# Graph attention layer with mixture-of-experts feed-forward and channel mixing

A Trainium2 kernel in raw Bass, and a series of changes to it. Each change is traced through the code, then its result is given.

The kernel keeps all node features in the SBUF buffer `X` and updates them by a graph attention stage, a gated expert stage, a linear graph stage and a channel-mixing stage. The vector engine builds one-hot edge matrices per window, the tensor engine sums their products in PSUM, the scalar engine copies each window into the two-slot `dump`, and the sync engine stores it to `graph_rows`. Each later stage normalises token tiles in `norm`, with gpsimd computing `rstd` by `pow`, then transposes them and multiplies them on the tensor engine. Every order between engines is an explicit semaphore count; many counters are preloaded with the number of free slots, and `Seq` counts same-engine waits, also across loop trips through `enter` and `leave`.

## The inputs

The reference program's inputs, by name, type and shape:

~~~text
x: float32 [1250, 1024]
src: int32 [40000]
dst: int32 [40000]
edge_weight: float32 [40000]
L0_gnn_W: float32 [1024, 1024]
L0_gnn_a: float32 [1, 2048]
L0_ffn_Wg: float32 [8, 1024]
L0_ffn_W1: float32 [8, 512, 1024]
L0_ffn_b1: float32 [8, 512]
L0_ffn_Wo: float32 [1024, 256]
L0_ffn_bo: float32 [1024]
L1_gnn_bias: float32 [1024]
L1_ffn_W_r: float32 [1024, 1024]
L1_ffn_W_k: float32 [1024, 1024]
L1_ffn_W_v: float32 [1024, 1024]
L1_ffn_mu_r: float32 [1024]
L1_ffn_mu_k: float32 [1024]
~~~

## The kernel

This version passes the check below. Parts that the changes do not touch are left out, as marked.

~~~python
from contextlib import ExitStack
import numpy as np
import concourse.bass as bass
from concourse import mybir
ALU = mybir.AluOpType
ACT = mybir.ActivationFunctionType
AX = mybir.AxisListType
F32 = mybir.dt.float32
F16 = mybir.dt.float16
BF16 = mybir.dt.bfloat16
I32 = mybir.dt.int32
P = 128
BANK = 512
LN_EPS = 1e-5
ROWSUM_EPS = 1e-5
TOPK_EPS = 1e-9
NEG_SLOPE = 0.1
FLT_MAX = 3.4028234e38
RING = 2
OH_RING = 4
def rows_bc(ap, shape):
    return ap.to_broadcast(shape)
def gnn_ffn_kernel(nc, x, src_cols, dst_cols, dst_rows, ew_cols, w0, a, wg_t, w1_t, b1, wo_t, bo, bias,
                   wr_t, wk_t, wv_t, mu_r, mu_k, out):
    N, D = x.shape
    T = -(-N // P)
    LAST = N - (T - 1) * P
    NP = T * P
    KD = D // P
    EP, NCH = src_cols.shape
    NST, EST = dst_rows.shape
    CPS = NCH // NST
    WIN = P // 4
    NWIN = NP // WIN
    HALF = NST // 2
    NE, _, H2 = w1_t.shape
    HID = H2 // 2
    KH = HID // P
    HW = D + 2
    EC = HW // 3
    SRC_CUTS = [(c, min(c + BANK, N)) for c in range(0, N, BANK)]
    assert T % 2 == 0 and HW % 3 == 0 and EC <= BANK and CPS * NST == NCH and NE == 8
    with ExitStack() as ctx:
        def sb(name, shape, dt=F32):
            return ctx.enter_context(nc.sbuf_tensor(name, shape, dt))
        def sem(name):
            return ctx.enter_context(nc.semaphore(name))
        ps = ctx.enter_context(nc.psum_tensor("ps", [P, 8, BANK], F32))
        X = sb("X", [P, T, D])
# ... lines 50 to 69 left out
        OH = g1[:, 0:OH_RING * CPS * N].rearrange("p (r c n) -> p r c n", r=OH_RING, c=CPS)
        o = OH_RING * CPS * N
        ST = g1[:, o:o + OH_RING * CPS * P].rearrange("p (r c n) -> p r c n", r=OH_RING, c=CPS)
# ... lines 73 to 75 left out
        WP = g1[:, o:o + 4 * NCH].rearrange("p (c q) -> p c q", q=4)
# ... lines 77 to 99 left out
        rng_i = a2[:, o + 5 * NST + 9:o + 5 * NST + 13].bitcast(I32)
        lower = a2[:, o + 5 * NST + 13:o + 5 * NST + 13 + NWIN]
        o += 5 * NST + 13 + NWIN
        assert o <= KD * D
        o = 0
        ET = a2[:, o:o + 2 * T * P].rearrange("p (r k n) -> p r k n", r=2, k=T)
        o += 2 * T * P
        CT = a2[:, o:o + 2 * T * P].rearrange("p (r k n) -> p r k n", r=2, k=T)
# ... lines 108 to 116 left out
        G = a0[:, 0:T * HID].rearrange("p (t n) -> p t n", t=T)
# ... lines 118 to 120 left out
        SG = a0[:, o:o + 2 * HID].rearrange("p (r n) -> p r n", r=2)
        TM = a0[:, o + 2 * HID:o + 4 * HID].rearrange("p (r n) -> p r n", r=2)
        o += 4 * HID
        GT = a0[:, o:o + 2 * HID].rearrange("p (r k n) -> p r k n", r=2, k=KH)
# ... lines 125 to 133 left out
        wt2 = hreg[:, 0:KD * D].rearrange("p (k d) -> p k d", k=KD)
        bias_bc = hreg[:, KD * D:(KD + 1) * D]
        Wr, Wk, Wv = w_view(a0), w_view(a1), w_view(hreg)
        xr = a2[:, 0:2 * D].rearrange("p (r k n) -> p r k n", r=2, k=KD)
        xk = a2[:, 2 * D:4 * D].rearrange("p (r k n) -> p r k n", r=2, k=KD)
        xd = a2[:, 4 * D:5 * D].rearrange("p (k n) -> p k n", k=KD)
        kact = a2[:, 5 * D:6 * D]
        kT = a2[:, 6 * D:7 * D].rearrange("p (k n) -> p k n", k=KD)
        rg = a2[:, 7 * D:8 * D]
        rv = hreg[:, KD * D:(KD + 1) * D]
        mu = sb("mu", [P, 2, KD])
        graph_rows = nc.dram_tensor("graph_rows", (4, NP, N), F32, kind="Internal").ap()
        ranges = nc.dram_tensor("ranges", (NWIN, 3), I32, kind="Internal").ap()
        ld_edges, ld_rows, ld_x, ld_w0, ld_a = (sem(s) for s in ("ld_edges", "ld_rows", "ld_x", "ld_w0", "ld_a"))
        ld_small, ld_wo, ld_bo, ld_wt, ld_wt2, ld_bias = (sem(s) for s in (
            "ld_small", "ld_wo", "ld_bo", "ld_wt", "ld_wt2", "ld_bias"))
        ld_w1 = [sem("ld_w1_0"), sem("ld_w1_1")]
        ld_ct = [sem("ld_ct_0"), sem("ld_ct_1")]
        ld_wr, ld_wk, ld_wv = sem("ld_wr"), sem("ld_wk"), sem("ld_wv")
        consts = sem("consts")
        pool_seq, dve_seq, act_seq = sem("pool_seq"), sem("dve_seq"), sem("act_seq")
        mxmn_ready, mxmn_bcast = sem("mxmn_ready"), sem("mxmn_bcast")
        cnt_ready, cnt_sum, rng_ready, rng_stored = sem("cnt_ready"), sem("cnt_sum"), sem("rng_ready"), sem("rng_stored")
        oh_ready, oh_used = sem("oh_ready"), sem("oh_used")
        win_done, win_copied = sem("win_done"), sem("win_copied")
        dump_stored = [sem("dump_stored_0"), sem("dump_stored_1")]
        var_ready, rstd_ready = sem("var_ready"), sem("rstd_ready")
        xn_ready, xn_used, xT_ready = sem("xn_ready"), sem("xn_used"), sem("xT_ready")
        h_acc, h_copied = sem("h_acc"), sem("h_copied")
# ... lines 163 to 169 left out
        wt_ready, n_acc, n_taken = sem("wt_ready"), sem("n_acc"), sem("n_taken")
        mix_ready, r_acc, r_gate, k_acc, k_act = (sem(s) for s in ("mix_ready", "r_acc", "r_gate", "k_acc", "k_act"))
        kt_acc, kt_ready, v_acc, v_taken, stored = (sem(s) for s in ("kt_acc", "kt_ready", "v_acc", "v_taken", "stored"))
        last_x = sem("last_x")
        def free(n):
            return n + 1
        def done(n, depth=RING):
            return n + 1 + depth
        class Seq:
            def __init__(self, eng, s):
                self.eng, self.s, self.base, self.k = eng, s, 0, 0
            def then(self, ins):
                self.inc(ins)
                self.eng.wait_ge(self.s, self.base + self.k)
            def inc(self, ins):
                ins.then_inc(self.s, 1)
                self.k += 1
            def enter(self, i, per):
                self.start, self.base, self.k, self.per = self.base + self.k, self.base + self.k + per * i, 0, per
            def leave(self, trips):
                assert self.k == self.per, self.k
                self.base, self.k = self.start + self.per * trips, 0
        H0, F0, N0, R0 = 0, T, 2 * T, 3 * T
        block = ctx.enter_context(nc.Block())
        @block.sync
        def _(sp):
            sp.dma_start(src_i[0:EP, :], src_cols).then_inc(ld_edges, 16)
            sp.dma_start(dst_i[0:EP, :], dst_cols).then_inc(ld_edges, 16)
            sp.dma_start(ew_f[0:EP, :], ew_cols).then_inc(ld_edges, 16)
            sp.dma_start(dsr_i[0:HALF, :, :], dst_rows.rearrange("(a p) e -> p a e", a=2)).then_inc(ld_rows, 16)
            sp.wait_ge(consts, 1)
            for t in range(T - 1):
                sp.dma_start(X[:, t, :], x[t * P:(t + 1) * P, :]).then_inc(ld_x, 16)
            sp.dma_start(X[0:LAST, T - 1, :], x[(T - 1) * P:N, :]).then_inc(ld_x, 16)
            sp.dma_start(w_view(a0), w0.rearrange("(k p) d -> p k d", p=P)).then_inc(ld_w0, 16)
            sp.dma_start(wg[:, :, :], wg_t.rearrange("(k p) e -> p k e", p=P)).then_inc(ld_small, 16)
            sp.dma_start(mu[:, 0, :], mu_r).then_inc(ld_small, 16)
            sp.dma_start(mu[:, 1, :], mu_k).then_inc(ld_small, 16)
            sp.wait_ge(rng_ready, 1)
            sp.dma_start(ranges, rng_i[0:NWIN, 0:3]).then_inc(rng_stored, 16)
            with sp.Fori(0, NWIN // 2) as i:
                for b in range(2):
                    at = sp.snap(2 * WIN * i + b * WIN)
                    sp.wait_ge(win_copied, done(2 * i + b))
                    sp.dma_start(graph_rows[:, bass.ds(at, WIN), :], dump[:, b, :]).then_inc(dump_stored[b], 16)
            sp.wait_ge(win_done, NWIN)
            for m in range(2):
                sp.dma_start(avec[:, m, :], a[0:1, m * D:(m + 1) * D].to_broadcast([P, D])).then_inc(ld_a, 16)
            for b in range(2):
                sp.wait_ge(dump_stored[b], 16 * (NWIN // 2))
            def load_counts(s, b, width):
                sp.dma_start(CT[:, b, :, 0:width], graph_rows[0].rearrange("(k p) n -> p k n", p=P)[:, :, s]
                             ).then_inc(ld_ct[b], 16)
            load_counts(slice(0, P), 0, P)
            load_counts(slice(P, 2 * P), 1, P)
            with sp.Fori(0, T // 2 - 2) as i:
                for b in range(2):
                    at = sp.snap(2 * P * i + (2 + b) * P)
                    sp.wait_ge(et_ready, 2 * i + b + 1)
                    load_counts(bass.ds(at, P), b, P)
            sp.wait_ge(et_ready, T - 3)
            load_counts(slice((T - 2) * P, (T - 1) * P), 0, P)
# ... lines 232 to 239 left out
            with sp.Fori(0, NE // 2 - 1) as i:
                for b in range(2):
                    e = sp.snap(2 * i + 2 + b)
                    sp.wait_ge(up_acc, T * (2 * i + b + 1))
                    sp.dma_start(W1[:, b, :, :], w1_t[bass.ds(e, 1)].rearrange("a (k p) n -> p (a k) n", p=P)
                                 ).then_inc(ld_w1[b], 16)
            sp.wait_ge(up_acc, T * NE)
# ... lines 247 to 262 left out
            with sp.Fori(0, T - 1) as t:
                at = sp.snap(t * P)
                sp.wait_ge(last_x, t + 1)
                sp.dma_start(out[bass.ds(at, P), :], X[:, bass.ds(t, 1), :].rearrange("p a d -> p (a d)")
                             ).then_inc(stored, 16)
            sp.wait_ge(last_x, T)
            sp.dma_start(out[(T - 1) * P:N, :], X[0:LAST, T - 1, :]).then_inc(stored, 16)
            sp.wait_ge(stored, 16 * T)
        @block.gpsimd
        def _(pool):
            seq = Seq(pool, pool_seq)
            pl = nc.gpsimd
            first = (LAST // 32) * 32
            pl.memset(X[first:P, T - 1, :], 0.0).then_inc(consts, 1)
            pool.wait_ge(consts, 1)
            seq.then(pl.memset(ident[:, :], 0.0))
            pl.affine_select(out=ident[:, :], in_=ident[:, :], compare_op=ALU.not_equal, fill=1.0, base=0,
                             pattern=[[-1, P]], channel_multiplier=1).then_inc(pool_seq, 1)
            pl.iota(iota_s[:, :], [[1, NP]], base=0, channel_multiplier=0,
                    allow_small_or_imprecise_dtypes=True).then_inc(pool_seq, 1)
            pl.iota(steps[:, 0, :], [[-1, NST]], base=NST, channel_multiplier=0,
                    allow_small_or_imprecise_dtypes=True).then_inc(pool_seq, 1)
            pl.iota(steps[:, 1, :], [[1, NST]], base=1, channel_multiplier=0,
                    allow_small_or_imprecise_dtypes=True).then_inc(pool_seq, 1)
            pl.iota(win_lo, [[0, 1]], base=0, channel_multiplier=WIN,
                    allow_small_or_imprecise_dtypes=True).then_inc(pool_seq, 1)
            pl.iota(rev[:, :], [[-1, NE]], base=NE, channel_multiplier=0,
                    allow_small_or_imprecise_dtypes=True).then_inc(pool_seq, 1)
            seq.then(pl.memset(lower[:, :], 1.0))
            seq.k += 6
            pool.wait_ge(pool_seq, 8)
            seq.then(pl.affine_select(out=lower[:, :], in_=lower[:, :], compare_op=ALU.is_gt, fill=0.0, base=0,
                                      pattern=[[1, NWIN]], channel_multiplier=-1))
            pl.memset(ones_row[:, :], 1.0).then_inc(pool_seq, 1)
            pl.memset(neg_half[:, :], -0.5).then_inc(pool_seq, 1)
            pl.memset(zeros[:, :], 0.0).then_inc(pool_seq, 1)
            pl.memset(xT[:, 0, :, 0:1], 0.0).then_inc(pool_seq, 1)
            pool.wait_ge(pool_seq, 13)
            pool.sem_inc(consts, 1)
            with pool.Fori(0, 4 * T) as n:
                pool.wait_ge(var_ready, n + 1)
                pl.tensor_tensor(rstd[:, :], var_eps[:, :], neg_half[:, :], ALU.pow).then_inc(rstd_ready, 1)
        @block.scalar
        def _(act):
            sc = nc.scalar
            act.sem_inc(win_copied, 2)
            act.sem_inc(xT_ready, 1)
            act.sem_inc(h_copied, RING)
            act.sem_inc(r_gate, 1)
            act.sem_inc(k_act, 1)
            def copy_xT(n, b, dst=None, taken=None, value=0):
                act.wait_ge(xn_used, done(n))
                if taken is not None:
                    act.wait_ge(taken, value)
                sc.copy(xT[:, b, :, 1:P + 1] if dst is None else dst,
                        ps[:, 6:8, :].rearrange("p a (k n) -> p (a k) n", n=P)).then_inc(xT_ready, 1)
            with act.Fori(0, NWIN // 2) as i:
                for b in range(2):
                    act.wait_ge(win_done, 2 * i + b + 1)
                    act.wait_ge(dump_stored[b], 16 * i)
                    src = ps[:, 3 * b:3 * b + 3, :].rearrange("p a n -> p (a n)")[:, 0:N]
                    sc.copy(dump[:, b, :], src).then_inc(win_copied, 1)
            def copy_h(t, b):
                act.wait_ge(h_acc, done(t))
                sc.copy(h[:, bass.ds(t, 1), 0:D].rearrange("p a d -> p (a d)"),
                        ps[:, 2 * b:2 * b + 2, :].rearrange("p a n -> p (a n)")).then_inc(h_copied, 1)
# ... lines 329 to 337 left out
            act.wait_ge(al_acc, 1)
            sc.copy(al_row[:, :], ps[:, 0:3, :].rearrange("p a n -> p (a n)")[:, 0:NP]).then_inc(al_ready, 1)
            def exp_scores(s, b):
                act.wait_ge(z_ready, s + 1)
                sc.activation(ET[:, b, :, :], ET[:, b, :, :], ACT.Exp, scale=-1.0).then_inc(exp_ready, 1)
            def exp_elu(s):
                act.wait_ge(neg_ready, s + 1)
                sc.activation(hm, hm, ACT.Exp).then_inc(elu_exp, 1)
# ... lines 346 to 372 left out
            def gates(t):
                act.wait_ge(r_acc, t + 1)
                act.wait_ge(v_taken, t + 1)
                sc.activation(rg, ps[:, 0:2, :].rearrange("p a n -> p (a n)"), ACT.Sigmoid).then_inc(r_gate, 1)
            def squares(t):
                act.wait_ge(k_acc, done(t))
                act.wait_ge(kt_acc, t + 1)
                sc.activation(kact, ps[:, 2:4, :].rearrange("p a n -> p (a n)"), ACT.Relu).then_inc(act_seq, 1)
                act.wait_ge(act_seq, t + 1)
                sc.activation(kact, kact, ACT.Square).then_inc(k_act, 1)
            def copy_kT(t):
                act.wait_ge(kt_acc, t + 2)
                act.wait_ge(v_acc, t + 1)
                sc.copy(kT, ps[:, 4:6, :].rearrange("p a (k n) -> p (a k) n", n=P)).then_inc(kt_ready, 1)
# ... lines 387 to 401 left out
        def _(dve):
# ... lines 403 to 408 left out
            dve.wait_ge(mxmn_ready, 2)
            dve.wait_ge(consts, 2)
            for m in range(2):
                for c in range(2):
                    v.tensor_copy(mxmn_bc[0:HALF, m, c, :], mxmn[0:HALF, m, c:c + 1].to_broadcast([HALF, NWIN])
                                  ).then_inc(mxmn_ready, 1)
            dve.wait_ge(ld_edges, 48)
# ... lines 416 to 424 left out
            W = slice(0, NWIN)
            mx, mn = ps[W, 6, 0:NST], ps[W, 6, NST:2 * NST]
            seq.then(v.tensor_scalar(rmask[W, 0], mn, float(1 - WIN), win_lo[W], ALU.add, ALU.is_le))
            seq.then(v.scalar_tensor_tensor(out=rmask[W, 0], in0=mx, scalar=win_lo[W], in1=rmask[W, 0],
                                            op0=ALU.is_ge, op1=ALU.mult))
            seq.then(v.tensor_tensor(rmask[W, 1:3], steps[W], rmask[W, 0:1].to_broadcast([NWIN, 2, NST]), ALU.mult))
            seq.then(v.tensor_reduce(rng_f[W, 0:2], rmask[W, 1:3], AX.X, ALU.max))
            seq.then(v.tensor_scalar(rng_f[W, 2:3], rng_f[W, 0:1], -1.0, float(NST), ALU.mult, ALU.add))
            seq.then(v.tensor_scalar(rng_f[W, 2:3], rng_f[W, 2:3], float(NST - 1), None, ALU.min))
            seq.then(v.tensor_tensor(rng_f[W, 3:4], rng_f[W, 1:2], rng_f[W, 2:3], ALU.subtract))
            v.tensor_scalar(rng_f[W, 3:4], rng_f[W, 3:4], 1.0, None, ALU.max).then_inc(cnt_ready, 1)
            dve.wait_ge(cnt_ready, 1)
            dve.wait_ge(cnt_sum, 1)
            seq.then(v.tensor_copy(rng_f[W, 4:5], ps[W, 7, 0:1]))
            seq.then(v.tensor_tensor(rng_f[W, 5:6], rng_f[W, 4:5], rng_f[W, 3:4], ALU.add))
            seq.then(v.tensor_tensor(rng_f[W, 6:7], rng_f[W, 2:3], rng_f[W, 4:5], ALU.subtract))
            seq.then(v.tensor_scalar(rng_f[W, 6:7], rng_f[W, 6:7], float(NWIN * NST), None, ALU.add))
            v.tensor_copy(rng_i[W, 0:3], rng_f[W, 4:7]).then_inc(rng_ready, 1)
            dve.wait_ge(rng_stored, 16)
            with dve.Fori(0, NWIN) as w:
                n0 = dve.value_load(ranges[bass.ds(w, 1), 0:1], min_val=0, max_val=NWIN * NST)
                n1 = dve.value_load(ranges[bass.ds(w, 1), 1:2], min_val=1, max_val=NWIN * NST)
                sh = dve.value_load(ranges[bass.ds(w, 1), 2:3], min_val=0, max_val=2 * NWIN * NST)
                with dve.Fori(n0, n1) as n:
                    st = nc.s_assert_within(dve.snap(n + sh - NWIN * NST), 0, NST - 1,
                                            skip_runtime_bounds_check_because="n runs over the window's steps")
                    r = dve.snap(n % OH_RING)
                    dve.wait_ge(oh_used, free(n))
                    for c in range(CPS):
                        v.tensor_scalar(OH[0:EP, bass.ds(r, 1), c, :].rearrange("p a n -> p (a n)"), iota_s[0:EP, 0:N],
                                        src_f[0:EP, bass.ds(st * CPS + c, 1)], None, ALU.is_equal)
                        ins = v.scalar_tensor_tensor(
                            out=ST[0:EP, bass.ds(r, 1), c, :].rearrange("p a (q n) -> p (a q) n", q=4),
                            in0=iota_s[0:EP, bass.ds(w * WIN, WIN)].rearrange("p (a n) -> p a n", a=1).to_broadcast([EP, 4, WIN]),
                            scalar=dst_f[0:EP, bass.ds(st * CPS + c, 1)],
                            in1=WP[0:EP, bass.ds(st * CPS + c, 1), :].rearrange("p a (q b) -> p (a q) b", b=1).to_broadcast([EP, 4, WIN]),
                            op0=ALU.is_equal, op1=ALU.mult)
                    ins.then_inc(oh_ready, 1)
            def norm(n, t, b):
                xt = X[:, bass.ds(t, 1), :].rearrange("p a d -> p (a d)")
                seq.inc(v.bn_stats(stats[:, 0, :], xt[:, 0:D // 2]))
                seq.then(v.bn_stats(stats[:, 1, :], xt[:, D // 2:D]))
                seq.inc(v.memset(var_eps[:, :], LN_EPS))
                seq.then(v.bn_aggr(mv[:, :], stats[:, :, :].rearrange("p a s -> p (a s)")))
                v.tensor_tensor(var_eps[:, :], var_eps[:, :], mv[:, 1:2], ALU.add).then_inc(var_ready, 1)
                dve.wait_ge(rstd_ready, n + 1)
                dve.wait_ge(xn_used, free(n))
                v.tensor_scalar(xn[:, b, :], xt, mv[:, 0:1], rstd[:, 0:1], ALU.subtract, ALU.mult
                                ).then_inc(xn_ready, 1)
            def dots(t):
                dve.wait_ge(h_copied, done(t))
                for m in range(2):
                    seq.then(v.tensor_tensor(ttr_junk, h[:, bass.ds(t, 1), 0:D].rearrange("p a d -> p (a d)"),
                                             avec[:, m, :], ALU.mult))
                    ins = v.tensor_reduce(alar[:, m, bass.ds(t, 1)], ttr_junk, AX.X, ALU.add)
                    if m == 0:
                        seq.then(ins)
                    else:
                        ins.then_inc(alar_ready, 1)
                        dve.wait_ge(alar_ready, t + 1)
            dve.wait_ge(ld_x, 16 * T)
            norm(0, 0, 0)
            dve.wait_ge(ld_a, 32)
            v.memset(h[:, :, D:D + 1], 1.0)
            seq.then(v.memset(h[:, :, D + 1:D + 2], 0.0))
            with dve.Fori(0, T // 2 - 1) as i:
                seq.enter(i, 14)
                norm(2 * i + 1, 2 * i + 1, 1)
                dots(2 * i)
                norm(2 * i + 2, 2 * i + 2, 0)
                dots(2 * i + 1)
                seq.leave(T // 2 - 1)
            norm(T - 1, T - 1, 1)
            dots(T - 2)
            dots(T - 1)
            def scores(s, b):
                dve.wait_ge(e_acc, free(s))
                seq.then(v.tensor_tensor(ET[:, b, :, :],
                                         al_row[:, bass.ds(s * P, P)].rearrange("p (a n) -> p a n", a=1).to_broadcast([P, T, P]),
                                         alar[:, 1, :].rearrange("p (t a) -> p t a", a=1).to_broadcast([P, T, P]), ALU.add))
                v.scalar_tensor_tensor(out=ET[:, b, :, :], in0=ET[:, b, :, :], scalar=NEG_SLOPE, in1=ET[:, b, :, :],
                                       op0=ALU.mult, op1=ALU.max).then_inc(z_ready, 1)
            def weigh(s, b, wait_ct):
                dve.wait_ge(exp_ready, s + 1)
                dve.wait_ge(ld_ct[b], wait_ct)
                v.scalar_tensor_tensor(out=ET[:, b, :, :], in0=ET[:, b, :, :], scalar=FLT_MAX, in1=CT[:, b, :, :],
                                       op0=ALU.min, op1=ALU.mult).then_inc(et_ready, 1)
            def attend(s, b):
                dve.wait_ge(e_acc, done(s))
                acc = ps[:, 3 * b:3 * b + 3, 0:EC]
                seq.then(v.tensor_scalar(small[:, 0:1], ps[:, 3 * b + 2, D - 2 * EC:D - 2 * EC + 1], ROWSUM_EPS, None, ALU.add))
                seq.then(v.reciprocal(small[:, 1:2], small[:, 0:1]))
                v.tensor_scalar(hv.rearrange("p (a n) -> p a n", a=3), acc, small[:, 1:2], None, ALU.mult
                                ).then_inc(e_taken, 1)
                dve.wait_ge(e_taken, done(s))
                v.tensor_scalar(hm, hv, 0.0, None, ALU.min).then_inc(neg_ready, 1)
                dve.wait_ge(elu_exp, s + 1)
                seq.then(v.scalar_tensor_tensor(out=hv, in0=hm, scalar=-1.0, in1=hv, op0=ALU.add, op1=ALU.max))
                xt = X[:, bass.ds(s, 1), :].rearrange("p a d -> p (a d)")
                v.tensor_tensor(xt, xt, hv[:, 0:D], ALU.add).then_inc(x1_ready, 1)
            dve.sem_inc(e_taken, RING)
            dve.wait_ge(al_ready, 1)
            scores(0, 0)
            weigh(0, 0, 16)
            with dve.Fori(0, T // 2 - 1) as i:
                seq.enter(i, 8)
                for j in range(2):
                    scores(2 * i + j + 1, (j + 1) % 2)
# ... lines 533 to 553 left out
            def top(scores_, k, onehot):
                seq.then(v.tensor_reduce(gs[:, k, :], scores_, AX.X, ALU.max))
                seq.then(v.tensor_tensor(onehot, scores_, bc(k), ALU.is_equal))
                seq.then(v.tensor_tensor(onehot, onehot, revb, ALU.mult))
                seq.then(v.tensor_reduce(gs[:, 5, :], onehot, AX.X, ALU.max))
                seq.then(v.tensor_tensor(onehot, onehot, bc(5), ALU.is_equal))
# ... lines 560 to 562 left out
            seq.then(v.tensor_tensor(gs[:, 6, :], gs[:, 3, :], gs[:, 4, :], ALU.add))
            seq.then(v.tensor_scalar(gs[:, 7, :], gs[:, 6, :], TOPK_EPS, None, ALU.add))
            seq.then(v.reciprocal(gs[:, 8, :], gs[:, 7, :]))
            seq.then(v.tensor_tensor(gs[:, 9, :], gs[:, 6, :], gs[:, 8, :], ALU.mult))
            seq.then(v.tensor_tensor(E2, E2, bc(3), ALU.mult))
            seq.then(v.tensor_tensor(E3, E3, bc(4), ALU.mult))
            seq.then(v.tensor_tensor(E2, E2, E3, ALU.add))
            seq.then(v.tensor_tensor(E2, E2, bc(8), ALU.mult))
            seq.then(v.memset(G, 0.0))
            dve.sem_inc(up_taken, 5)
            with dve.Fori(0, NE) as e:
                seq.enter(e, T)
                for t in range(T):
                    dve.wait_ge(sig_ready, T * e + t + 1)
                    v.scalar_tensor_tensor(out=TM[:, t % 2, :], in0=ps[:, t % 5, 0:HID],
                                           scalar=gat[:, 2, t, bass.ds(e, 1)], in1=SG[:, t % 2, :],
                                           op0=ALU.mult, op1=ALU.mult).then_inc(up_taken, 1)
                    dve.wait_ge(up_taken, T * e + t + 6)
                    seq.then(v.tensor_tensor(G[:, t, :], G[:, t, :], TM[:, t % 2, :], ALU.add))
                seq.leave(NE)
            dve.sem_inc(G_ready, 1)
            dve.wait_ge(ld_bo, 16)
            for t in range(T):
                dve.wait_ge(down_acc, t + 1)
                acc = ps[:, 2 * (t % 2):2 * (t % 2) + 2, :].rearrange("p a n -> p (a n)")
                seq.then(v.tensor_tensor(X[:, t, :], X[:, t, :], acc, ALU.add))
                v.scalar_tensor_tensor(out=X[:, t, :], in0=bo_bc, scalar=gs[:, 9, t:t + 1], in1=X[:, t, :],
                                       op0=ALU.mult, op1=ALU.add).then_inc(down_taken, 1)
            dve.wait_ge(down_taken, T)
            norm(N0, 0, 0)
            dve.wait_ge(ld_wt, 16)
            dve.wait_ge(ld_wt2, 16)
            v.tensor_tensor(WTg, WTg, wt2, ALU.add).then_inc(wt_ready, 1)
            dve.wait_ge(wt_ready, 1)
            dve.wait_ge(ld_wt2, 32)
            v.tensor_tensor(WTg, WTg, wt2, ALU.add).then_inc(wt_ready, 1)
            dve.wait_ge(ld_bias, 16)
            def add_graph(t, b):
                dve.wait_ge(n_acc, done(t))
                xt = X[:, bass.ds(t, 1), :].rearrange("p a d -> p (a d)")
                v.tensor_tensor(xt, xt, ps[:, 2 * b:2 * b + 2, :].rearrange("p a n -> p (a n)"), ALU.add
                                ).then_inc(n_taken, 1)
                dve.wait_ge(n_taken, done(t))
                seq.then(v.tensor_tensor(xt, xt, bias_bc, ALU.add))
            dve.sem_inc(n_taken, RING)
            with dve.Fori(0, T // 2 - 1) as i:
                seq.enter(i, 10)
                norm(N0 + 2 * i + 1, 2 * i + 1, 1)
                add_graph(2 * i, 0)
                norm(N0 + 2 * i + 2, 2 * i + 2, 0)
                add_graph(2 * i + 1, 1)
                seq.leave(T // 2 - 1)
            norm(N0 + T - 1, T - 1, 1)
            add_graph(T - 2, 0)
            add_graph(T - 1, 1)
            def mix(t, b, first=False):
                dve.wait_ge(xT_ready, R0 + t + 2)
                dve.wait_ge(k_acc, free(t))
                if not first:
                    seq.then(v.tensor_copy(xT[:, b, :, 0:1], xT[:, 1 - b, :, P:P + 1]))
                now, before = xT[:, b, :, 1:P + 1], xT[:, b, :, 0:P]
                seq.then(v.tensor_tensor(xd, now, before, ALU.subtract))
                for m, dst in ((0, xr), (1, xk)):
                    seq.then(v.tensor_tensor(dst[:, b], xd, mu[:, m, :].rearrange("p (k a) -> p k a", a=1).to_broadcast([P, KD, P]),
                                             ALU.mult))
                    ins = v.tensor_tensor(dst[:, b], dst[:, b], before, ALU.add)
                    if m == 0:
                        seq.then(ins)
                    else:
                        ins.then_inc(mix_ready, 1)
                        dve.wait_ge(mix_ready, t + 1)
            def finish(t):
                dve.wait_ge(v_acc, t + 2)
                dve.wait_ge(r_gate, t + 2)
                v.tensor_tensor(rv, rg, ps[:, 4:6, :].rearrange("p a n -> p (a n)"), ALU.mult).then_inc(v_taken, 1)
                dve.wait_ge(v_taken, t + 2)
                xt = X[:, bass.ds(t, 1), :].rearrange("p a d -> p (a d)")
                v.tensor_tensor(xt, xt, rv, ALU.add).then_inc(last_x, 1)
                dve.wait_ge(last_x, t + 1)
            dve.sem_inc(v_taken, 1)
            norm(R0, 0, 0)
            mix(0, 0, first=True)
            norm(R0 + 1, 1, 1)
            mix(1, 1)
            with dve.Fori(0, T // 2 - 1) as i:
                seq.enter(i, 18)
                for j in range(2):
                    norm(R0 + 2 * i + j + 2, 2 * i + j + 2, j)
                    mix(2 * i + j + 2, j)
                    finish(2 * i + j)
                seq.leave(T // 2 - 1)
            finish(T - 2)
            finish(T - 1)
        @block.tensor
        def _(pe):
            mm = nc.tensor.matmul
            pe.sem_inc(oh_used, OH_RING)
            pe.sem_inc(xn_used, RING)
# ... lines 661 to 667 left out
            for m in range(2):
                for c in range(2):
                    last = mm(ps[0:NWIN, 6, m * NST + c * HALF:m * NST + (c + 1) * HALF], mxmn_bc[0:HALF, m, c, :],
                              ident[0:HALF, 0:HALF], start=True, stop=True)
            last.then_inc(mxmn_bcast, 1)
            pe.wait_ge(cnt_ready, 1)
            mm(ps[0:NWIN, 7, 0:1], lower[0:NWIN, :], rng_f[0:NWIN, 3:4], start=True, stop=True).then_inc(cnt_sum, 1)
            pe.wait_ge(rng_stored, 16)
            with pe.Fori(0, NWIN // 2) as i:
                for b in range(2):
                    n0 = pe.value_load(ranges[bass.ds(2 * i + b, 1), 0:1], min_val=0, max_val=NWIN * NST)
                    n1 = pe.value_load(ranges[bass.ds(2 * i + b, 1), 1:2], min_val=1, max_val=NWIN * NST)
                    pe.wait_ge(win_copied, 2 * i + b + 1)
                    for j in range(3):
                        mm(ps[:, 3 * b + j, 0:2], zeros[:, :], zeros[:, 0:2], start=True, stop=True)
                    with pe.Fori(n0, n1) as n:
                        r = pe.snap(n % OH_RING)
                        pe.wait_ge(oh_ready, n + 1)
                        for c in range(CPS):
                            for j, (lo, hi) in enumerate(SRC_CUTS):
                                last = mm(ps[:, 3 * b + j, 0:hi - lo],
                                          ST[0:EP, bass.ds(r, 1), c, :].rearrange("p a n -> p (a n)"),
                                          OH[0:EP, bass.ds(r, 1), c, lo:hi].rearrange("p a n -> p (a n)"),
                                          start=False, stop=True, skip_group_check=True)
                        last.then_inc(oh_used, 1)
                    mm(ps[:, 7, 0:2], zeros[:, :], zeros[:, 0:2], start=True, stop=True).then_inc(win_done, 1)
            def turn(n, b):
                pe.wait_ge(xn_ready, n + 1)
                pe.wait_ge(xT_ready, n + 1)
                for k in range(KD):
                    last = nc.tensor.transpose(ps[:, 6 + k // 4, (k % 4) * P:(k % 4 + 1) * P],
                                               xn[:, b, k * P:(k + 1) * P], ident[:, :])
                last.then_inc(xn_used, 1)
            def product(bank, lhs, rhs, k_tiles):
                for half in range(2):
                    for k in range(k_tiles):
                        last = mm(ps[:, bank + half, :], lhs(k), rhs[:, k, half * BANK:(half + 1) * BANK],
                                  start=(k == 0), stop=(k == k_tiles - 1))
                return last
            def x_rows(b):
                return lambda k: xT[:, b, k, 1:P + 1]
            def project(t, n, b, w, taken, acc):
                pe.wait_ge(xT_ready, n + 2)
                pe.wait_ge(taken, free(t))
                product(2 * b, x_rows(b), w, KD).then_inc(acc, 1)
            def token_loop(base, w, taken, acc):
                turn(base, 0)
                with pe.Fori(0, T // 2 - 1) as i:
                    for j in range(2):
                        turn(base + 2 * i + j + 1, (j + 1) % 2)
                        project(2 * i + j, base + 2 * i + j, j, w, taken, acc)
                turn(base + T - 1, 1)
                project(T - 2, base + T - 2, 0, w, taken, acc)
                project(T - 1, base + T - 1, 1, w, taken, acc)
            pe.wait_ge(ld_w0, 16)
            pe.wait_ge(win_copied, NWIN + 2)
            token_loop(H0, w_view(a0), h_copied, h_acc)
            pe.wait_ge(alar_ready, T)
            pe.wait_ge(h_copied, done(T - 1))
            for t in range(T):
                last = mm(ps[:, t // 4, (t % 4) * P:(t % 4 + 1) * P], alar[:, 0, t:t + 1].to_broadcast([P, P]),
# ... lines 729 to 740 left out
            def gate(t):
                pe.wait_ge(xT_ready, F0 + t + 2)
                for k in range(KD):
                    last = mm(ps[:, 5, t * NE:(t + 1) * NE], xT2[:, t, k, :], wg[:, k, :],
                              start=(k == 0), stop=(k == KD - 1))
                last.then_inc(gate_acc, 1)
            pe.wait_ge(ld_small, 64)
            pe.wait_ge(e_taken, done(T - 1))
            turn(F0, 0)
            for t in range(1, T):
# ... lines 751 to 778 left out
            def gates_and_keys(t, b):
                pe.wait_ge(mix_ready, t + 1)
                pe.wait_ge(r_gate, t + 1)
                product(0, lambda k: xr[:, b, k, :], Wr, KD).then_inc(r_acc, 1)
                pe.wait_ge(k_act, t + 1)
                product(2, lambda k: xk[:, b, k, :], Wk, KD).then_inc(k_acc, 1)
            def turn_keys(t):
                pe.wait_ge(k_act, t + 2)
                pe.wait_ge(v_taken, t + 1)
                for k in range(KD):
                    last = nc.tensor.transpose(ps[:, 4 + k // 4, (k % 4) * P:(k % 4 + 1) * P],
                                               kact[:, k * P:(k + 1) * P], ident[:, :])
                last.then_inc(kt_acc, 1)
            def values(t):
                pe.wait_ge(kt_ready, t + 1)
                product(4, lambda k: kT[:, k, :], Wv, KD).then_inc(v_acc, 1)
            pe.wait_ge(n_taken, done(T - 1))
            for s in (ld_wr, ld_wk, ld_wv):
                pe.wait_ge(s, 16)
# ... lines 798 to 811 left out
EDGES_PER_CHUNK = 125
CHUNKS_PER_STEP = 2
def kernel(x, src, dst, edge_weight, L0_gnn_W, L0_gnn_a, L0_ffn_Wg, L0_ffn_W1, L0_ffn_b1, L0_ffn_Wo, L0_ffn_bo,
# ... lines 815 to 817 left out
    def columns(e):
        return np.ascontiguousarray(np.asarray(e).reshape(-1, EDGES_PER_CHUNK).T)
    def turned(w):
        return np.ascontiguousarray(np.swapaxes(np.asarray(w), -1, -2))
# ... lines 822 to 842 left out
    args = [nc.dram_tensor(n, v.shape, mybir.dt.from_np(v.dtype), kind="ExternalInput").ap() for n, v in arrays.items()]
    out = nc.dram_tensor("out", x.shape, F32, kind="ExternalOutput").ap()
# ... lines 845 to 848 left out
~~~

## The check

Each version is built for the chip and then run in the instruction-level simulator with its race detector on. The run must end, and the outputs must be finite and agree with the reference within bounds. A version can fail by a data race (a PSUM bank conflict among them), a semaphore race, a deadlock, NaN or inf, wrong values, a read of memory that it has not written, or a refusal by the build. The simulator fills memory that was never written with NaN and refuses most reads of bytes that still belong to an earlier tile.

## Change 1, to the kernel above

~~~diff
--- before.py
+++ after.py
@@ -179,11 +179,9 @@
             def __init__(self, eng, s):
                 self.eng, self.s, self.base, self.k = eng, s, 0, 0
             def then(self, ins):
-                self.inc(ins)
-                self.eng.wait_ge(self.s, self.base + self.k)
-            def inc(self, ins):
                 ins.then_inc(self.s, 1)
                 self.k += 1
+                self.eng.wait_ge(self.s, self.base + self.k)
             def enter(self, i, per):
                 self.start, self.base, self.k, self.per = self.base + self.k, self.base + self.k + per * i, 0, per
             def leave(self, trips):
@@ -462,11 +460,11 @@
                     ins.then_inc(oh_ready, 1)
             def norm(n, t, b):
                 xt = X[:, bass.ds(t, 1), :].rearrange("p a d -> p (a d)")
-                seq.inc(v.bn_stats(stats[:, 0, :], xt[:, 0:D // 2]))
+                seq.then(v.bn_stats(stats[:, 0, :], xt[:, 0:D // 2]))
                 seq.then(v.bn_stats(stats[:, 1, :], xt[:, D // 2:D]))
-                seq.inc(v.memset(var_eps[:, :], LN_EPS))
+                dve.wait_ge(ld_x, 16 * T)
                 seq.then(v.bn_aggr(mv[:, :], stats[:, :, :].rearrange("p a s -> p (a s)")))
-                v.tensor_tensor(var_eps[:, :], var_eps[:, :], mv[:, 1:2], ALU.add).then_inc(var_ready, 1)
+                v.tensor_scalar(var_eps[:, :], mv[:, 1:2], LN_EPS, None, ALU.add).then_inc(var_ready, 1)
                 dve.wait_ge(rstd_ready, n + 1)
                 dve.wait_ge(xn_used, free(n))
                 v.tensor_scalar(xn[:, b, :], xt, mv[:, 0:1], rstd[:, 0:1], ALU.subtract, ALU.mult
@@ -488,7 +486,7 @@
             v.memset(h[:, :, D:D + 1], 1.0)
             seq.then(v.memset(h[:, :, D + 1:D + 2], 0.0))
             with dve.Fori(0, T // 2 - 1) as i:
-                seq.enter(i, 14)
+                seq.enter(i, 12)
                 norm(2 * i + 1, 2 * i + 1, 1)
                 dots(2 * i)
                 norm(2 * i + 2, 2 * i + 2, 0)
@@ -606,7 +604,7 @@
                 seq.then(v.tensor_tensor(xt, xt, bias_bc, ALU.add))
             dve.sem_inc(n_taken, RING)
             with dve.Fori(0, T // 2 - 1) as i:
-                seq.enter(i, 10)
+                seq.enter(i, 8)
                 norm(N0 + 2 * i + 1, 2 * i + 1, 1)
                 add_graph(2 * i, 0)
                 norm(N0 + 2 * i + 2, 2 * i + 2, 0)
@@ -645,7 +643,7 @@
             norm(R0 + 1, 1, 1)
             mix(1, 1)
             with dve.Fori(0, T // 2 - 1) as i:
-                seq.enter(i, 18)
+                seq.enter(i, 16)
                 for j in range(2):
                     norm(R0 + 2 * i + j + 2, 2 * i + j + 2, j)
                     mix(2 * i + j + 2, j)
~~~

The change drops `Seq.inc`, makes both `bn_stats` calls in `norm` wait, adds an `ld_x` wait there, replaces the `var_eps` memset and add with one `tensor_scalar`, and lowers three `seq.enter` counts. Two things are to be checked: whether each `seq.enter` count equals the `seq` increments of its loop body, and whether `var_eps` is rewritten only after gpsimd's `pow` has read its previous value.

After the change `norm` calls `seq.then` three times: twice for `bn_stats`, once for `bn_aggr`. Its other instructions increment `var_ready` and `xn_ready`. `dots` adds three, `add_graph` one, a `mix` that is not `first` five, and `finish` none. The first loop holds two `norm` and two `dots`, 6 + 6 = 12. The second holds two `norm` and two `add_graph`, 6 + 2 = 8. The third is 2 × (3 + 5) = 16. These are the three numbers given to `seq.enter`, so the assertion in `leave` holds and each wait names the increment just attached.

For call n, gpsimd waits for `var_ready` at n + 1, reads `var_eps` in `pow`, and `rstd_ready` rises when `pow` completes. The vector engine waits `rstd_ready, n + 1` inside the same `norm`. The `tensor_scalar` of the next call, which overwrites `var_eps`, is therefore issued after that read is over.

The added wait asks for 16 * T on `ld_x`; T loads of 16 supply exactly that, so it cannot block.

Verdict: it passes the check.

Result: the version passed the check.

## Change 2, on top of change 1

~~~diff
--- before.py
+++ after.py
@@ -461,8 +461,9 @@
             def norm(n, t, b):
                 xt = X[:, bass.ds(t, 1), :].rearrange("p a d -> p (a d)")
                 seq.then(v.bn_stats(stats[:, 0, :], xt[:, 0:D // 2]))
-                seq.then(v.bn_stats(stats[:, 1, :], xt[:, D // 2:D]))
+                stats_in = v.bn_stats(stats[:, 1, :], xt[:, D // 2:D])
                 dve.wait_ge(ld_x, 16 * T)
+                seq.then(stats_in)
                 seq.then(v.bn_aggr(mv[:, :], stats[:, :, :].rearrange("p a s -> p (a s)")))
                 v.tensor_scalar(var_eps[:, :], mv[:, 1:2], LN_EPS, None, ALU.add).then_inc(var_ready, 1)
                 dve.wait_ge(rstd_ready, n + 1)
@@ -636,7 +637,6 @@
                 dve.wait_ge(v_taken, t + 2)
                 xt = X[:, bass.ds(t, 1), :].rearrange("p a d -> p (a d)")
                 v.tensor_tensor(xt, xt, rv, ALU.add).then_inc(last_x, 1)
-                dve.wait_ge(last_x, t + 1)
             dve.sem_inc(v_taken, 1)
             norm(R0, 0, 0)
             mix(0, 0, first=True)
~~~

The change attaches the `seq` increment of the second `bn_stats` in `norm` after the `ld_x` wait is issued, and removes the `last_x` wait that ends `finish`. Two things are to be checked: whether `bn_aggr` still waits for that `bn_stats` to complete its write of `stats`, and whether each write of `rv` is ordered after the previous `finish` has read `rv`.

`stats_in` names the second `bn_stats`, and `seq.then(stats_in)` still attaches its increment to that instruction and waits for the total including it before `bn_aggr` is issued. The `ld_x` wait in between asks for 16 * T, which the T loads supply. `bn_aggr` is ordered behind both halves of `stats`.

In `finish(t)` a multiply writes `rv` and raises `v_taken`; the add then reads `rv` and raises `last_x`, which the vector engine no longer awaits. The last loop trip ends with `finish(T - 3)`, and `finish(T - 2)` follows directly. Its multiply waits for `r_gate` at T, raised by `gates(T - 2)`. That waited for `v_taken` at T - 1: one preload plus T - 2 multiplies. The `v_acc` wait leads through `values`, `copy_kT` and `turn_keys` to the same count.

Both chains stop at the multiply of `finish(T - 3)`, one instruction before its add. The Trainium skill's "VectorE: DVE Perf Modes" calls the gap between Vector ops start-to-start spacing, not a fence. The new write of `rv`, in `hreg`, is unordered against that read.

Verdict: it fails with a data race.

Result: the version failed with a data race.

~~~text
RaceCondition: Single-core race (core 0)
WRITE(hreg) without proper synchronization with prior op READ(hreg) which is DVE instruction #1459, but this WRITE is only synchronized with DVE instructions through #1458.
Prior Instruction I-1835 : DVE TensorTensor out=[dt.float32@X_set:R[DVE_tmp_1842][[10240, 128], [1, 1024]]] in=[dt.float32@X_set:R[DVE_tmp_1842][[10240, 128], [1, 1024]], dt.float32@hreg_set+8192:[[10260, 128], [1, 1024]]] op=AluOpType.add  update:S[last_x]++1
Current Instruction I-1848 : DVE TensorTensor wait:S[r_gate]>=10 out=[dt.float32@hreg_set+8192:[[10260, 128], [1, 1024]]] in=[dt.float32@a2_set+7168:[[8192, 128], [1, 1024]], dt.float32@ps_set+2048:[[4096, 128], [1, 1024]]] op=AluOpType.mult  update:S[v_taken]++1
~~~

## Change 3, on top of change 1

~~~diff
--- before.py
+++ after.py
@@ -436,15 +436,15 @@
             seq.then(v.tensor_copy(rng_f[W, 4:5], ps[W, 7, 0:1]))
             seq.then(v.tensor_tensor(rng_f[W, 5:6], rng_f[W, 4:5], rng_f[W, 3:4], ALU.add))
             seq.then(v.tensor_tensor(rng_f[W, 6:7], rng_f[W, 2:3], rng_f[W, 4:5], ALU.subtract))
-            seq.then(v.tensor_scalar(rng_f[W, 6:7], rng_f[W, 6:7], float(NWIN * NST), None, ALU.add))
+            seq.then(v.tensor_scalar(rng_f[W, 6:7], rng_f[W, 6:7], float(NP * NST), None, ALU.add))
             v.tensor_copy(rng_i[W, 0:3], rng_f[W, 4:7]).then_inc(rng_ready, 1)
             dve.wait_ge(rng_stored, 16)
             with dve.Fori(0, NWIN) as w:
                 n0 = dve.value_load(ranges[bass.ds(w, 1), 0:1], min_val=0, max_val=NWIN * NST)
                 n1 = dve.value_load(ranges[bass.ds(w, 1), 1:2], min_val=1, max_val=NWIN * NST)
-                sh = dve.value_load(ranges[bass.ds(w, 1), 2:3], min_val=0, max_val=2 * NWIN * NST)
+                sh = dve.value_load(ranges[bass.ds(w, 1), 2:3], min_val=0, max_val=2 * NP * NST)
                 with dve.Fori(n0, n1) as n:
-                    st = nc.s_assert_within(dve.snap(n + sh - NWIN * NST), 0, NST - 1,
+                    st = nc.s_assert_within(dve.snap(n + sh - NP * NST), 0, NST - 1,
                                             skip_runtime_bounds_check_because="n runs over the window's steps")
                     r = dve.snap(n % OH_RING)
                     dve.wait_ge(oh_used, free(n))
@@ -461,8 +461,9 @@
             def norm(n, t, b):
                 xt = X[:, bass.ds(t, 1), :].rearrange("p a d -> p (a d)")
                 seq.then(v.bn_stats(stats[:, 0, :], xt[:, 0:D // 2]))
-                seq.then(v.bn_stats(stats[:, 1, :], xt[:, D // 2:D]))
+                stats_in = v.bn_stats(stats[:, 1, :], xt[:, D // 2:D])
                 dve.wait_ge(ld_x, 16 * T)
+                seq.then(stats_in)
                 seq.then(v.bn_aggr(mv[:, :], stats[:, :, :].rearrange("p a s -> p (a s)")))
                 v.tensor_scalar(var_eps[:, :], mv[:, 1:2], LN_EPS, None, ALU.add).then_inc(var_ready, 1)
                 dve.wait_ge(rstd_ready, n + 1)
~~~

The change biases the stored window shift by `NP * NST` instead of `NWIN * NST`, and attaches the second `bn_stats` increment in `norm` after the `ld_x` wait. Two things are to be checked: whether `st` comes out the same step index within the bounds declared for `sh`, and whether `bn_aggr` runs only after both halves of `stats` are written.

`rng_f[W, 6:7]` holds the window's first step, from `rng_f[W, 2:3]`, minus the prefix count `rng_f[W, 4:5]` that is stored as `n0`; the constant is added last. The loop computes `n + sh - NP * NST`, so the constant cancels and `st` is n - n0 + first step, as with the smaller constant.

Each window counts 1 to NST steps, so n0 is at most NWIN * NST, and NP is 32 * NWIN. Hence `sh` is positive and at most NP * NST + NST - 1, below the declared `2 * NP * NST`. `mx` and `mn` share one bank of 512, so NST is at most 256; `al_row` takes NP columns from three banks, so NP is at most 1536. The sum stays under 393,472, far below the 2^24 up to which the Trainium skill's "VectorE: DVE Perf Modes" gives exact integers.

In `norm`, `seq.then(stats_in)` attaches its increment to the second `bn_stats` and waits for it. The first was awaited by its own `seq.then`, so `bn_aggr` reads two finished halves.

Verdict: it passes the check.

Result: the version passed the check.

## Change 4, on top of change 1

~~~diff
--- before.py
+++ after.py
@@ -208,7 +208,7 @@
             with sp.Fori(0, NWIN // 2) as i:
                 for b in range(2):
                     at = sp.snap(2 * WIN * i + b * WIN)
-                    sp.wait_ge(win_copied, done(2 * i + b))
+                    sp.wait_ge(win_copied, 2 * i + b + 1)
                     sp.dma_start(graph_rows[:, bass.ds(at, WIN), :], dump[:, b, :]).then_inc(dump_stored[b], 16)
             sp.wait_ge(win_done, NWIN)
             for m in range(2):
@@ -461,8 +461,9 @@
             def norm(n, t, b):
                 xt = X[:, bass.ds(t, 1), :].rearrange("p a d -> p (a d)")
                 seq.then(v.bn_stats(stats[:, 0, :], xt[:, 0:D // 2]))
-                seq.then(v.bn_stats(stats[:, 1, :], xt[:, D // 2:D]))
+                stats_in = v.bn_stats(stats[:, 1, :], xt[:, D // 2:D])
                 dve.wait_ge(ld_x, 16 * T)
+                seq.then(stats_in)
                 seq.then(v.bn_aggr(mv[:, :], stats[:, :, :].rearrange("p a s -> p (a s)")))
                 v.tensor_scalar(var_eps[:, :], mv[:, 1:2], LN_EPS, None, ALU.add).then_inc(var_ready, 1)
                 dve.wait_ge(rstd_ready, n + 1)
~~~

The change makes the sync engine's `graph_rows` stores wait for `win_copied` at `2 * i + b + 1` instead of `done(2 * i + b)`, and attaches the second `bn_stats` increment after the `ld_x` wait. Two things are to be checked: whether the awaited `win_copied` value implies the copy into `dump[:, b, :]` has finished, and whether `bn_aggr` waits for both writes of `stats`.

`act.sem_inc(win_copied, 2)` stands at the head of the scalar program, so `win_copied` is 2 before any copy. The copy of window w raises it to w + 3, the value `done(w)` names. The store now waits for w + 1: 1 for window 0 and 2 for window 1, both met by the preload alone.

Once `rng_ready` is up, the sync engine queues the `ranges` store and goes straight on to the store of `dump[:, 0, :]`. What fills that slot is `sc.copy(dump[:, b, :], src)`, which waits for `win_done` at 1. The tensor engine raises `win_done` only after accumulating window 0, and it first waits `rng_stored, 16`, the landing of the `ranges` store. The `graph_rows` store reads a slot whose copy has not begun, so it reads unwritten memory. From window 2 on, the awaited value covers only copies through w - 2, so those stores could take the old window.

The other place holds: `seq.then(stats_in)` waits for the second `bn_stats` before `bn_aggr`, and the first has its own wait.

Verdict: it reads memory that it has not written, or goes out of bounds.

Result: the version read memory that it had not written, or went out of bounds.

~~~text
RuntimeError: Attempt to read data for sbuf tensor a2 (id: 10) accessed memory that's uninitialized
~~~
